# A change to a kernel

A Trainium2 kernel in Tile for eight cores. Each change is traced through the code before it is run; then its result is given, and at the end why.

## The reference

~~~python
import numpy as np
import jax
import jax.numpy as jnp
def _softmax(x, axis=-1):
    return jax.nn.softmax(x, axis=axis)
def _gelu(x):
    return jax.nn.gelu(x, approximate=True)
def _silu(x):
    return jax.nn.silu(x)
def _sigmoid(x):
    return jax.nn.sigmoid(x)
def _layernorm(x, axis=-1, eps=1e-05):
    m = jnp.mean(x, axis=axis, keepdims=True)
    v = jnp.var(x, axis=axis, keepdims=True)
    return (x - m) / jnp.sqrt(v + eps)
def _scatter_add(tgt, idx, src, axis=0):
    return tgt.at[idx].add(src)
def _segment_sum(src, seg, n):
    return jax.ops.segment_sum(src, seg, n)
kernel_name = 'mk_macaron_d1_jaxref_r8_1f7e15'
def setup_float32(seed: int=0):
    np.random.seed(seed)
    _w = jnp.asarray
    def _L0_attn_setup():
        import jax, jax.numpy as jnp
        import numpy as np
        from math import log2, floor
        HEADS = 16
        DIM_HEAD = 64
        SCALE = DIM_HEAD ** (-0.5)
        def _get_slopes(heads):
            def pow2_slopes(n):
                start = 2 ** (-2 ** (-(log2(n) - 3)))
                return [start * start ** i for i in range(n)]
            if log2(heads).is_integer():
                return pow2_slopes(heads)
            c = 2 ** floor(log2(heads))
            return pow2_slopes(c) + pow2_slopes(2 * c)[0::2][:heads - c]
        key = jax.random.key(0)
        k1, k2, k3 = jax.random.split(key, 3)
        b, n, dim = (2, 256, 128)
        inner = HEADS * DIM_HEAD
        x = jax.random.normal(k1, (b, n, dim), dtype=jnp.float32)
        w_qkv = jax.random.normal(k2, (dim, 3 * inner), dtype=jnp.float32) * dim ** (-0.5)
        w_out = jax.random.normal(k3, (inner, dim), dtype=jnp.float32) * inner ** (-0.5)
        b_out = jnp.zeros((dim,), dtype=jnp.float32)
        return {'x': x, 'w_qkv': w_qkv, 'w_out': w_out, 'b_out': b_out}
    _L0_attn_in = _L0_attn_setup()
    def _L0_ffn_setup():
        import jax, jax.numpy as jnp
        import numpy as np
        import math
        BETA = 0.9
        THRESHOLD = 1.0
        NUM_STEPS = 5
        ALPHA = 2.0
        @jax.custom_vjp
        def spike_fn(u):
            return (u > 0).astype(u.dtype)
        def _spike_fwd(u):
            return (spike_fn(u), u)
        def _spike_bwd(u, g):
            s = jnp.pi / 2.0 * ALPHA * u
            return (g * (ALPHA / 2.0) / (1.0 + s * s),)
        spike_fn.defvjp(_spike_fwd, _spike_bwd)
        key = jax.random.key(0)
        k1, k2, k3 = jax.random.split(key, 3)
        n_embd = 128
        x = jax.random.normal(k1, (4, 256, n_embd), dtype=jnp.float32)
        W_fc = jax.random.normal(k2, (4 * n_embd, n_embd), dtype=jnp.float32) / math.sqrt(n_embd)
        W_proj = jax.random.normal(k3, (n_embd, 4 * n_embd), dtype=jnp.float32) / math.sqrt(4 * n_embd)
        return {'x': x, 'W_fc': W_fc, 'W_proj': W_proj}
    _L0_ffn_in = _L0_ffn_setup()
    _d = {'L0_attn_x': _L0_attn_in['x'], 'L0_attn_w_qkv': _L0_attn_in['w_qkv'], 'L0_attn_w_out': _L0_attn_in['w_out'], 'L0_attn_b_out': _L0_attn_in['b_out'], 'L0_ffn_W_fc': _L0_ffn_in['W_fc'], 'L0_ffn_W_proj': _L0_ffn_in['W_proj']}
    _x0 = _d['L0_attn_x']
    _d['L0_attn_x'] = jax.random.normal(jax.random.fold_in(jax.random.key(0), 1), (16, 512, 128), dtype=_x0.dtype)
    del _x0
    return _d
def reference_float32(L0_attn_x, L0_attn_w_qkv, L0_attn_w_out, L0_attn_b_out, L0_ffn_W_fc, L0_ffn_W_proj):
    def _L0_attn_ref(x, w_qkv, w_out, b_out):
        import jax, jax.numpy as jnp
        import numpy as np
        from math import log2, floor
        HEADS = 16
        DIM_HEAD = 64
        SCALE = DIM_HEAD ** (-0.5)
        def _get_slopes(heads):
            def pow2_slopes(n):
                start = 2 ** (-2 ** (-(log2(n) - 3)))
                return [start * start ** i for i in range(n)]
            if log2(heads).is_integer():
                return pow2_slopes(heads)
            c = 2 ** floor(log2(heads))
            return pow2_slopes(c) + pow2_slopes(2 * c)[0::2][:heads - c]
        b, n, _ = x.shape
        qkv = x @ w_qkv
        q, k, v = jnp.split(qkv, 3, axis=-1)
        def to_heads(t):
            return t.reshape(b, n, HEADS, DIM_HEAD).transpose(0, 2, 1, 3)
        q, k, v = map(to_heads, (q, k, v))
        q = q * SCALE
        sim = jnp.einsum('bhid,bhjd->bhij', q, k)
        slopes = jnp.asarray(_get_slopes(HEADS), dtype=sim.dtype)[:, None, None]
        i = jnp.arange(n)
        rel = -jnp.abs(i[None, :] - i[:, None]).astype(sim.dtype)
        sim = sim + rel[None, :, :] * slopes
        causal = jnp.triu(jnp.ones((n, n), dtype=bool), 1)
        mask_value = -jnp.finfo(sim.dtype).max
        sim = jnp.where(causal, mask_value, sim)
        attn = jax.nn.softmax(sim, axis=-1)
        out = jnp.einsum('bhij,bhjd->bhid', attn, v)
        out = out.transpose(0, 2, 1, 3).reshape(b, n, HEADS * DIM_HEAD)
        return out @ w_out + b_out
    def _L0_ffn_ref(x, W_fc, W_proj):
        import jax, jax.numpy as jnp
        import numpy as np
        import math
        BETA = 0.9
        THRESHOLD = 1.0
        NUM_STEPS = 5
        ALPHA = 2.0
        @jax.custom_vjp
        def spike_fn(u):
            return (u > 0).astype(u.dtype)
        def _spike_fwd(u):
            return (spike_fn(u), u)
        def _spike_bwd(u, g):
            s = jnp.pi / 2.0 * ALPHA * u
            return (g * (ALPHA / 2.0) / (1.0 + s * s),)
        spike_fn.defvjp(_spike_fwd, _spike_bwd)
        h = jnp.square(jax.nn.relu(jnp.einsum('bsd,fd->bsf', x, W_fc)))
        y = jnp.einsum('bsf,df->bsd', h, W_proj)
        def step(mem, _):
            reset = jax.lax.stop_gradient(spike_fn(mem - THRESHOLD))
            mem_new = BETA * mem + y - reset * THRESHOLD
            spk = spike_fn(mem_new - THRESHOLD)
            return (mem_new, spk)
        mem0 = jnp.zeros_like(y)
        _, spks = jax.lax.scan(step, mem0, None, length=NUM_STEPS)
        return jnp.sum(spks, axis=0) / NUM_STEPS
    x = L0_attn_x
    x = x + 0.5 * _L0_ffn_ref(_layernorm(x, axis=-1), L0_ffn_W_fc, L0_ffn_W_proj)
    x = x + _L0_attn_ref(_layernorm(x, axis=-1), L0_attn_w_qkv, L0_attn_w_out, L0_attn_b_out)
    x = x + 0.5 * _L0_ffn_ref(_layernorm(x, axis=-1), L0_ffn_W_fc, L0_ffn_W_proj)
    return x
_drawn_inputs = setup_float32
def setup_float32(seed=0):
    import zlib
    import numpy as np
    out = dict(_drawn_inputs(seed))
    spreads = {'L0_attn_b_out': (0.0, 0.1)}
    factors = {}
    for name, (base, spread) in spreads.items():
        noise = np.random.default_rng([zlib.crc32(name.encode()), seed]).standard_normal(out[name].shape)
        drawn = base * np.exp(spread * noise) if base else spread * noise
        out[name] = jnp.asarray(drawn.astype(out[name].dtype))
    for name, factor in factors.items():
        out[name] = (out[name] * factor).astype(out[name].dtype)
    return out
def setup_inputs():
    return {k: jnp.asarray(v).astype(jnp.bfloat16) for k, v in setup_float32(0).items()}
def reference(**inputs):
    out = reference_float32(**{k: v.astype(jnp.float32) for k, v in inputs.items()})
    return jax.tree.map(lambda v: v.astype(jnp.bfloat16), out)
~~~

## The kernel

This version passes the check below. Parts that the changes do not touch are left out, as marked.

~~~python
import math
from contextlib import ExitStack
import numpy as np
import ml_dtypes
import concourse.bass as bass
import concourse.tile as tile
from concourse import mybir
BF = mybir.dt.bfloat16
F32 = mybir.dt.float32
OP = mybir.AluOpType
ACTF = mybir.ActivationFunctionType
NCORES = 8
H = 16
LIM0 = 1.0
DH = 64
D = 128
NTOK = 512
EPS = 1e-5
VW = 66
HV = 4
def input_shard_spec():
    return {"L0_attn_x": (("core_a", "core_b", "hbm"), None, None)}
def _slopes():
    start = 2.0 ** (-(2.0 ** -(math.log2(H) - 3)))
    return [start * start**i for i in range(H)]
def _spikes(y):
    mem, cnt, reset = 0.0, 0, 0.0
    for _ in range(5):
        reset = 1.0 if mem > 1.0 else 0.0
        mem = 0.9 * mem + y - reset
        cnt += 1 if mem > 1.0 else 0
    return cnt
def _lif_thresholds():
    ts = []
    for k in range(1, 6):
        lo, hi = 0.0, 3.0
        for _ in range(80):
            mid = 0.5 * (lo + hi)
            if _spikes(mid) >= k:
                hi = mid
            else:
                lo = mid
        ts.append(hi)
    return ts
def _alibi_weights():
    sl = np.array(_slopes())
    w = np.zeros((128, 4, H))
    jl = np.arange(128)[:, None]
    for jb in range(4):
        w[:, jb, :HV] = np.exp(sl[None, :HV] * (jl - 127) + 40.0)
        w[:, jb, HV:] = np.exp(sl[None, HV:] * (jb * 128 + jl - 511) + 40.0)
    return w
ENG = ("PE", "ACT", "DVE", "POOL")
UNITS = [(0, 0), (0, 1), (1, 0), (1, 1)]
ANY = ["m", "o", "s"]
MASK_DVE = False
SPLIT_A = [False, False, False, False]
FUSED_A = [False, False, False, False]
FUSED_C = [False, False, False, False]
SPLIT_C = [False, False, False, True]
RSTD_ACT = ["a00", "a00n", "a01", "a01n", "a10", "a11", "a10n", "a11n", "c00", "c01", "c10", "c11"]
MERGE_O = False
WARM = 6
SLOTS = {"m": 2, "o": 2, "s": 2, "x": 2, "p": 4, "h": 3, "r": 4, "t": 2}
XN_ACT = []
NORM2 = [[], [], [], []]
READY = {"x0": 2400.0, "x1": 3300.0, "wfc": 2950.0, "ident": 3100.0, "wpj": 3800.0, "wk": 4600.0, "wq": 5400.0, "alibi": 5600.0,
         "wv": 6300.0, **{f"warm{i}": 7000.0 + 650.0 * i for i in range(14)}, "cap": 6500.0, "wout": 7800.0}
SWITCH = 109.0
PRIO = None
PICK = None
class Buf:
    def __init__(self, pools, shape, dt):
        self.pools, self.shape, self.dt = pools, shape, dt
        self.left, self.pool, self.t = 0, None, None
class Op:
    __slots__ = ("alts", "reads", "writes", "bufs", "prio", "cp", "start", "eng", "n", "r")
    def __init__(self, alts, reads, writes, bufs, prio):
        self.alts, self.reads, self.writes, self.bufs, self.prio = alts, reads, writes, bufs, prio
        for b in bufs:
            b.left += 1
def _lat(src, dst):
    if src == dst:
        return {"PE": 0.0, "DVE": 125.0, "ACT": 140.0, "POOL": 100.0}[src]
    return 230.0 if src == "PE" else 190.0
def is_s(o):
    return o.writes[0][0] == "S" and "PE" in o.alts
def plan(ops, ready, slots, prio, pick):
    writer = {}
    for i, o in enumerate(ops):
        o.n, o.r = i, None
        for w in o.writes:
            writer[w] = o
    users = {}
    for o in ops:
        for r in o.reads:
            users.setdefault(r, []).append(o)
    need = {o.n: len({r for r in o.reads if r in writer}) for o in ops}
    topo = [o for o in ops if need[o.n] == 0]
    for o in topo:
# ... lines 101 to 104 left out
    for o in reversed(topo):
        tail = 0.0
        for w in o.writes:
            for v in users.get(w, ()):
                tail = max(tail, v.cp + 150.0)
        o.cp = tail + min(c for c, _ in o.alts.values())
    for o in ops:
        o.prio = prio[o.n] if prio else 15000.0 * o.prio[1] - o.cp
        if pick and pick[o.n] >= 0:
            e = list(o.alts)[pick[o.n]]
            o.alts = {e: o.alts[e]}
    done = {k: (t, None) for k, t in ready.items()}
    missing = {o.n: len({r for r in o.reads if r not in done}) for o in ops}
    free = {e: 0.0 for e in ENG}
    avail = {p: [0.0] * n for p, n in slots.items()}
# ... lines 120 to 125 left out
    def rdy(o, e):
        if o.r is None:
            o.r = {q: max([done[k][0] + (_lat(done[k][1], q) if done[k][1] else 0.0) for k in o.reads], default=0.0) for q in o.alts}
        return o.r[e]
    n_done, last_s = 0, False
    while n_done < len(ops):
        nxt = float("inf")
        progress = False
        for e in ENG:
            if free[e] > t:
                nxt = min(nxt, free[e])
                continue
            first = None
            for o in pend + [None]:
                if e == "PE" and first is not None:
                    if o is None or o.prio > first.prio + 1500.0:
                        o = first
                    elif is_s(o) != last_s:
                        continue
                if o is None:
                    break
                if e not in o.alts:
                    continue
                r = rdy(o, e)
                if r > t:
                    nxt = min(nxt, r)
                    continue
                c = o.alts[e][0]
                better = False
                for e2, (c2, _) in o.alts.items():
                    if e2 != e and max(t, free[e2], rdy(o, e2)) + c2 < t + c - 1:
                        better = True
                if better:
                    continue
                need = [b for b in o.bufs if id(b) not in held]
                pick, ok = {}, True
                used = {}
                for b in need:
                    found = None
                    for p in b.pools:
                        cand = [s for s in range(len(avail[p])) if avail[p][s] <= t and (p, s) not in used]
                        if cand:
                            found = (p, cand[0])
                            break
                        for v in avail[p]:
                            if t < v < float("inf"):
                                nxt = min(nxt, v)
                    if not found:
                        ok = False
                        break
                    used[found] = 1
                    pick[id(b)] = found
                if not ok:
                    continue
                if e == "PE":
                    if first is None and is_s(o) != last_s:
                        first = o
                        continue
                    c += SWITCH if is_s(o) != last_s else 0.0
                    last_s = is_s(o)
# ... lines 186 to 197 left out
                for w in o.writes:
                    done[w] = (t + c, e)
                    for v in users.get(w, ()):
                        missing[v.n] -= 1
                pend = [q for q in pend if q is not o]
                new = {v.n: v for w in o.writes for v in users.get(w, ()) if missing[v.n] == 0 and not hasattr(v, "start")}
                pend = sorted(pend + [v for v in new.values() if v not in pend], key=lambda q: q.prio)
                out.append(o)
                n_done += 1
                progress = True
                nxt = min(nxt, free[e])
                break
        if not progress:
            if nxt == float("inf"):
                raise RuntimeError(f"stuck at {t}: {[(q.reads, q.writes, [b.pools for b in q.bufs], q.alts.keys()) for q in pend][:12]} {avail}")
            t = nxt
    return sorted(out, key=lambda o: (o.start, o.n)), max(free.values())
def kernel(tc, ins, outs):
    nc = tc.nc
    x, wqkv, wout = ins["L0_attn_x"], ins["L0_attn_w_qkv"], ins["L0_attn_w_out"]
    bout, wfc, wproj = ins["L0_attn_b_out"], ins["L0_ffn_W_fc"], ins["L0_ffn_W_proj"]
    out = outs[0]
    thr = _lif_thresholds()
    sl = _slopes()
    aw = _alibi_weights()
    ident_d = nc.inline_tensor(np.eye(128).astype(ml_dtypes.bfloat16), name="ident_c")
    dec = np.zeros((128, 3, HV))
    for d in range(3):
        for h in range(HV):
            dec[:, d, h] = np.exp(-128.0 * (d + 1) * sl[h])
    aw_d = nc.inline_tensor(np.concatenate([aw.reshape(128, 64), dec.reshape(128, 12)], axis=1).astype(np.float32), name="alibi_c")
    ii, jj = np.arange(NTOK)[:, None], np.arange(NTOK)[None, :]
    rel_np = np.where(jj <= ii, jj - ii, -1e30).astype(np.float32).reshape(4, 128, NTOK).transpose(1, 0, 2).reshape(128, -1)
    rel_d = nc.inline_tensor(np.ascontiguousarray(rel_np), name="rel_c")
    slp_d = nc.inline_tensor(np.tile(np.array(sl, np.float32), (128, 1)), name="slopes_c")
    cap_np = np.where(np.arange(128)[None, :] >= np.arange(128)[:, None], 3.0e38, 0.0)
    cap_d = nc.inline_tensor(np.tile(cap_np, (1, 2)).astype(ml_dtypes.bfloat16), name="cap_c")
    pid_groups = [list(range(NCORES))]
    units = UNITS
    last = units[-1]
    with (
        tc.sbuf_pool(name="const", bufs=1) as cp,
        tc.sbuf_pool(name="big", bufs=1) as bp,
        tc.sbuf_pool(name="safe", bufs=1) as sfp,
        ExitStack() as slot_pools,
    ):
        slot = {(p, i): slot_pools.enter_context((tc.psum_pool if p in "mos" else tc.sbuf_pool)(name=f"{p}{i}", bufs=1))
                for p, n in SLOTS.items() for i in range(n)}
        ps_m, ps_s = slot["m", 0], slot["s", 0]
        xs = bp.tile([128, 2, 2, 2, D], BF, name="xs")
        ident = cp.tile([128, 128], BF, name="ident")
        wfc_s = cp.tile([128, 4, D], BF, name="wfc_s")
        wpj_s = cp.tile([128, 512], BF, name="wpj_s")
        wqkv_s = cp.tile([128, 3072], BF, name="wqkv_s")
        alc = cp.tile([128, 76], F32, name="alc")
        cap = cp.tile([128, 2, 128], BF, name="cap")
        wout_s = cp.tile([128, 8, D], BF, name="wout_s")
        bias = cp.tile([1, D], BF, name="bias")
        row1 = cp.tile([1, 128], BF, name="row1")
        mhalf = cp.tile([128, 2], F32, name="mhalf")
        epsc = cp.tile([128, 2], F32, name="epsc")
        alibi = alc[:, 0:64].rearrange("p (a b) -> p a b", b=H)
        decay = alc[:, 64:76].rearrange("p (a b) -> p a b", b=HV)
        nc.scalar.preload_act_table_set("natural_log_exp_and_others")
        nc.sync.dma_start(out=xs[:, 0], in_=x[0].rearrange("(h p k) d -> p h k d", p=128, k=2))
        nc.sync.dma_start(out=wfc_s[:], in_=wfc.rearrange("(p k) d -> p k d", k=4))
        nc.sync.dma_start(out=ident[:], in_=ident_d[:, :])
        nc.sync.dma_start(out=xs[:, 1], in_=x[1].rearrange("(h p k) d -> p h k d", p=128, k=2))
        nc.sync.dma_start(out=wpj_s[:], in_=wproj[:, :])
        for i in (1, 0):
            nc.sync.dma_start(out=wqkv_s[:, i * 1024:(i + 1) * 1024], in_=wqkv[:, i * 1024:(i + 1) * 1024])
        nc.sync.dma_start(out=alc[:], in_=aw_d[:, :])
        nc.sync.dma_start(out=wqkv_s[:, 2048:3072], in_=wqkv[:, 2048:3072])
        if MASK_DVE:
            nc.sync.dma_start(out=cap[:].rearrange("p a b -> p (a b)"), in_=cap_d[:, :])
        nc.sync.dma_start(out=bias[:], in_=bout[:].unsqueeze(0))
        nc.sync.dma_start(out=wout_s[:], in_=wout.rearrange("(k p) d -> p k d", p=128))
        nc.gpsimd.memset(epsc[:, 0:1], EPS)
        nc.gpsimd.memset(epsc[:, 1:2], 100.0 * EPS)
        nc.gpsimd.memset(mhalf[:], -0.5)
        nc.gpsimd.memset(row1[:], 1.0)
        zero = cp.tile([128, 512], BF, name="zero")
        nc.vector.memset(zero[:], 0.0)
        warm = ps_s.tile([128, 512], F32, name="s0")
        for _ in range(WARM):
            nc.tensor.matmul(warm[:], zero[:, 0:128], zero[:], start=True, stop=True)
        wfcT = cp.tile([128, 4, 128], BF, name="wfcT")
        wpjT = cp.tile([128, 4, 128], BF, name="wpjT")
        QT = [bp.tile([128, 8, NTOK], BF, name=f"QT{b}") for b in range(2)]
        KT = [bp.tile([128, 8, NTOK], BF, name=f"KT{b}") for b in range(2)]
        VA = [bp.tile([128, 4, H, VW], BF, name=f"VA{b}") for b in range(2)]
        VX = [[bp.tile([128, 3 - jb, HV, VW], BF, name=f"VX{b}_{jb}") for jb in range(3)] for b in range(2)]
        def per_unit(shape, dt, name):
            return {u: bp.tile(shape, dt, name=f"{name}{u[0]}{u[1]}") for u in units}
        x0 = per_unit([128, 2, D], F32, "x0_")
        x1 = per_unit([128, 2, D], F32, "x1_")
        x2 = per_unit([128, 2, D], F32, "x2_")
        x3 = per_unit([128, 2, D], F32, "x3_")
        xT2 = per_unit([128, 256], BF, "xT2_")
        mine = per_unit([128, 2, D], BF, "mine")
        every = per_unit([128, 8, 2 * D], BF, "every")
        O = per_unit([128, 8, 2, 2, DH], BF, "O")
        RC = per_unit([128, 8, 2, 2, 2], F32, "RC")
        floor = cp.tile([128, 4, H], F32, name="floor")
        viol = cp.tile([128, 4, 2], F32, name="viol")
        fl = cp.tile([128, 4, 2], F32, name="fl")
        ones = cp.tile([128, 1], F32, name="ones")
        fl_mine = cp.tile([1, 8], F32, name="fl_mine")
        fl_every = cp.tile([1, 8, 8], F32, name="fl_every")
        fl_sum = cp.tile([1, 1], F32, name="fl_sum")
        fl_int = cp.tile([1, 1], mybir.dt.int32, name="fl_int")
# ... lines 309 to 312 left out
        def op(prio, alts, reads, writes, bufs=()):
            ops.append(Op(alts, list(reads), list(writes), list(bufs), prio))
        def tl(buf):
            if buf.t is None:
                buf.t = slot[buf.pool].tile(buf.shape, buf.dt, name=f"{buf.pool[0]}{buf.pool[1]}")
            return buf.t
        def copy_alts(fn, act, dve):
            return {"ACT": (act, lambda: fn(nc.scalar.copy)), "DVE": (dve, lambda: fn(nc.vector.tensor_copy))}
        def o_prep():
            for name, srcf, dst in (("wfcT", lambda k: wfc_s[:, k], wfcT), ("wpjT", lambda k: wpj_s[:].rearrange("d (p k) -> d k p", k=4)[:, k], wpjT)):
                pb = Buf(ANY, [128, 4, 128], BF)
                def tr(pb=pb, srcf=srcf):
                    for k in range(4):
                        nc.tensor.transpose(tl(pb)[:, k], srcf(k), ident[:])
                op(("A", 0), {"PE": (430, tr)}, [name[:3], "ident"], [name + "_p"], [pb])
                op(("A", 0), copy_alts(lambda c, pb=pb, dst=dst: c(out=dst[:], in_=tl(pb)[:]), 478, 598), [name + "_p"], [name], [pb])
            for b in range(2):
# ... lines 330 to 333 left out
        def o_warm():
            for i in range(14):
                wb = Buf(["s"], [128, 512], F32)
                op(("G", 0), {"PE": (265, lambda wb=wb: nc.tensor.matmul(tl(wb)[:], zero[:, 0:128], zero[:], start=True, stop=True))},
                   [f"warm{i}"], [f"warmed{i}"], [wb])
        def parts(split):
            return [(0, 1), (1, 2)] if split else [(0, 2)]
        def o_ln(pr, tag, src, eps_i, split, src_keys, dst, nat, pools, slow):
            for k0, k1 in parts(split):
                n = k1 - k0
                key = f"{tag}{k0}{k1}"
                bst, bmv, brs, bxn = (bp.tile(s, t, name=f"{nm}_{key}") for s, t, nm in (
                    ([128, n, 6], F32, "st"), ([128, n, 2], F32, "mv"), ([128, n], F32, "rs"), ([128, n, D], BF, "xn")))
                pb = Buf(pools, [128, n, 128], BF)
                def stats(k0=k0, k1=k1, bst=bst, bmv=bmv):
                    for k in range(k0, k1):
                        nc.vector.bn_stats(out=bst[:, k - k0], in_=src[:, k])
                    for k in range(k0, k1):
                        nc.vector.bn_aggr(out=bmv[:, k - k0], in_=bst[:, k - k0])
                def rstd_pool(bmv=bmv, brs=brs, n=n):
                    nc.gpsimd.tensor_scalar(out=brs[:], in0=bmv[:, :, 1], scalar1=EPS if eps_i == 0 else 100.0 * EPS, scalar2=None, op0=OP.add)
                    nc.gpsimd.tensor_tensor(out=brs[:], in0=brs[:], in1=mhalf[:, 0:n], op=OP.pow)
                def norm(e, k0=k0, k1=k1, bmv=bmv, brs=brs, bxn=bxn):
                    for k in range(k0, k1):
                        e.tensor_scalar(out=bxn[:, k - k0], in0=src[:, k], scalar1=bmv[:, k - k0, 0:1], scalar2=brs[:, k - k0:k - k0 + 1],
                                        op0=OP.subtract, op1=OP.mult)
                def tr(bxn=bxn, pb=pb, n=n):
                    for k in range(n):
                        nc.tensor.transpose(tl(pb)[:, k], bxn[:, k], ident[:])
                def ev(c, pb=pb, k0=k0, k1=k1):
                    if nat:
                        c(out=dst.rearrange("d (p k) -> d k p", k=2)[:, k0:k1], in_=tl(pb)[:])
                    else:
                        c(out=dst[:, k0 * 128:k1 * 128], in_=tl(pb)[:].rearrange("p a b -> p (a b)"))
                op(pr, {"DVE": (203 * n + 200, stats)}, src_keys(k0, k1), [key + "s"])
                def rstd_ln(bmv=bmv, brs=brs):
                    nc.scalar.activation(out=brs[:], in_=bmv[:, :, 1], func=ACTF.Ln, bias=epsc[:, eps_i:eps_i + 1])
                def rstd_exp(brs=brs):
                    nc.scalar.activation(out=brs[:], in_=brs[:], func=ACTF.Exp, scale=-0.5)
# ... lines 373 to 381 left out
                if tag in XN_ACT:
                    bnm = bp.tile([128, n], F32, name=f"nm_{key}")
                    def nm(bmv=bmv, brs=brs, bnm=bnm):
                        nc.vector.scalar_tensor_tensor(out=bnm[:], in0=bmv[:, :, 0], scalar=-1.0, in1=brs[:], op0=OP.mult, op1=OP.mult)
                    def norm_act(k0=k0, k1=k1, bnm=bnm, brs=brs, bxn=bxn):
                        for k in range(k0, k1):
                            nc.scalar.activation(out=bxn[:, k - k0], in_=src[:, k], func=ACTF.Identity, bias=bnm[:, k - k0:k - k0 + 1],
                                                 scale=brs[:, k - k0:k - k0 + 1])
# ... lines 390 to 392 left out
                op(pr, na, xr, [key + "x"])
                op(pr, {"PE": (20 + 55 * n, tr)}, [key + "x", "ident"], [key + "t"], [pb])
                op(pr, copy_alts(ev, 55 + 107 * n, 60 + (133 if nat else 75) * n), [key + "t"], [f"{tag}T{k}" for k in range(k0, k1)], [pb])
        def o_ffn(pr, tag, xT, resid, dst, split, rkeys, pools, fused):
            hB = Buf(["h"], [128, 4, 256], BF)
            for k0, k1 in parts(split):
# ... lines 399 to 401 left out
                for f0, f1 in fs:
                    key = f"{tag}h{k0}{f0}"
                    pb = Buf(pools, [128, f1 - f0, n * 128], F32)
                    def mm(pb=pb, f0=f0, f1=f1, c0=c0, c1=c1):
                        for f in range(f0, f1):
                            nc.tensor.matmul(tl(pb)[:, f - f0], wfcT[:, f], xT[:, c0:c1], start=True, stop=True)
                    def hv(f0=f0, f1=f1, c0=c0, c1=c1):
                        return tl(hB)[:, f0:f1, c0:c1]
                    op(pr, {"PE": (280, mm)}, [f"{tag}T{k}" for k in range(k0, k1)] + ["wfcT"], [key + "m"], [pb])
                    if fused:
                        op(pr, {"DVE": (600, lambda pb=pb, hv=hv: nc.vector.scalar_tensor_tensor(
# ... lines 413 to 420 left out
                def ym(yb=yb, k0=k0, k1=k1):
                    for k in range(k0, k1):
                        for f in range(4):
                            nc.tensor.matmul(tl(yb)[:, k - k0], tl(hB)[:, f, k * 128:(k + 1) * 128], wpjT[:, f], start=f == 0, stop=f == 3)
                key = f"{tag}y{k0}"
                op(pr, {"PE": (264 * n, ym)}, [f"{tag}h{k0}{f0}" for f0, _ in fs] + ["wpjT"], [key + "_0"], [yb, hB])
                for i, t in enumerate(thr):
                    def lif(i=i, t=t, yb=yb, k0=k0, k1=k1):
                        d = dst[:, k0:k1]
                        nc.vector.scalar_tensor_tensor(out=d, in0=tl(yb)[:], scalar=t, in1=resid[:, k0:k1] if i == 0 else d,
                                                       op0=OP.is_gt, op1=OP.add)
                    w = [f"{key}_{i + 1}"] + ([f"{tag}F{k}" for k in range(k0, k1)] if i == 4 else [])
                    op(pr, {"DVE": (70 + 133 * n, lif)}, [f"{key}_{i}"] + (rkeys(k0, k1) if i == 0 else []), w, [yb])
        def o_pre(u, split, pools, fused):
            b, half = u
            pr = ("A", units.index(u))
            t = f"a{b}{half}"
            xu = xs[:, b, half]
            op(pr, {"POOL": (812, lambda: nc.gpsimd.tensor_scalar(out=x0[u][:], in0=xu, scalar1=10.0, scalar2=None, op0=OP.mult)),
                    "ACT": (306, lambda: nc.scalar.mul(out=x0[u][:], in_=xu, mul=10.0))}, [f"x{b}"], [t + "x0"])
            xT = bp.tile([128, 256], BF, name="xT" + t)
            o_ln(pr, t, xu, 0, split, lambda k0, k1: [f"x{b}"], xT, False, pools, True)
            o_ffn(pr, t, xT, x0[u], x1[u], split, lambda k0, k1: [t + "x0"], pools, fused)
            o_ln(("N", pr[1]), t + "n", x1[u], 1, split, lambda k0, k1: [f"{t}F{k}" for k in range(k0, k1)], xT2[u][:], True, pools, True)
        def o_qkv(u, pools):
            b, half = u
            pr = ("Q", units.index(u))
            t = f"a{b}{half}n"
            xk = [t + "T0", t + "T1"]
            for g in range(4):
                for nm, w0, dst in (("q", 0, QT[b]), ("k", 1024, KT[b])):
                    pb = Buf(pools, [128, 2, 256], F32)
                    def mm(pb=pb, g=g, w0=w0):
                        for k in range(2):
                            p = 2 * g + k
                            nc.tensor.matmul(tl(pb)[:, k], wqkv_s[:, w0 + p * 128:w0 + (p + 1) * 128], xT2[u][:], start=True, stop=True)
                    key = f"{nm}{b}{half}{g}"
                    op(pr, {"PE": (263, mm)}, xk + ["w" + nm], [key + "p"], [pb])
                    op(pr, copy_alts(lambda c, pb=pb, dst=dst, g=g: c(out=dst[:, 2 * g:2 * g + 2, half * 256:half * 256 + 256], in_=tl(pb)[:]), 478, 598),
                       [key + "p"], [key], [pb])
                if g % 2 == 0:
                    prv = ("V", pr[1])
                    for k in range(2):
                        jb, vg = 2 * half + k, g // 2
                        pb = Buf(pools, [128, 8, DH], F32)
                        key = f"v{b}{jb}{vg}"
                        op(prv, {"PE": (263, lambda pb=pb, k=k, vg=vg: nc.tensor.matmul(
                            tl(pb)[:].rearrange("p a b -> p (a b)"), xT2[u][:, k * 128:(k + 1) * 128],
                            wqkv_s[:, 2048 + vg * 512:2048 + (vg + 1) * 512], start=True, stop=True))}, xk + ["wv"], [key + "p"], [pb])
                        op(prv, {"DVE": (605, lambda pb=pb, jb=jb, vg=vg: nc.vector.tensor_tensor(
                            out=VA[b][:, jb, 8 * vg:8 * vg + 8, 0:64], in0=tl(pb)[:],
                            in1=alibi[:, jb, 8 * vg:8 * vg + 8].unsqueeze(2).broadcast_to([128, 8, DH]), op=OP.mult))},
                           [key + "p", f"va64_{b}", f"va65_{b}"], [key], [pb])
                        if vg == 0:
                            for d in range(3 - jb):
                                def vx(e, d=d, jb=jb):
                                    e.tensor_tensor(out=VX[b][jb][:, d], in0=VA[b][:, jb, 0:HV, :],
                                                    in1=decay[:, d].unsqueeze(2).broadcast_to([128, HV, VW]), op=OP.mult)
                                op(prv, {"POOL": (585, lambda vx=vx: vx(nc.gpsimd)), "DVE": (340, lambda vx=vx: vx(nc.vector))} if jb + d >= 1 else
                                   {"DVE": (340, lambda vx=vx: vx(nc.vector)), "POOL": (585, lambda vx=vx: vx(nc.gpsimd))}, [key], [f"vx{b}{jb}{d}"])
        def pcol(half, jb, ib):
            if half == 0:
                return (0, {(0, 0): 0, (0, 1): 128, (1, 1): 256}[(jb, ib)])
            return {(3, 3): (0, 0), (0, 2): (0, 128), (0, 3): (0, 256), (2, 2): (1, 0), (2, 3): (1, 128),
                    (1, 2): (1, 256), (1, 3): (1, 384)}[(jb, ib)]
        def o_b(u):
            b, half = u
            pr = ("B", units.index(u))
            if half == 0:
                groups = [[(0, 0, 0, 256), (1, 256, 128, 256)]]
            else:
                groups = [[(3, 0, 384, 512), (0, 128, 256, 512)], [(2, 0, 256, 512), (1, 256, 256, 512)]]
            prev = []
            for p in range(8):
                pt = Buf(["p"], [128, 2, 2, 512], BF)
                for gi, grp in enumerate(groups):
                    n = sum(i1 - i0 for _, _, i0, i1 in grp)
                    sb = Buf(["s"], [128, 2, 512], F32)
                    def smm(sb=sb, grp=grp, p=p):
                        for jb, c, i0, i1 in grp:
                            for e in range(2):
                                nc.tensor.matmul(tl(sb)[:, e, c:c + i1 - i0], KT[b][64 * e:64 * e + 64, p, jb * 128:(jb + 1) * 128],
                                                 QT[b][64 * e:64 * e + 64, p, i0:i1], start=True, stop=True)
                    def ex(sb=sb, pt=pt, n=n, gi=gi):
                        nc.scalar.activation(out=tl(pt)[:, gi, :, 0:n], in_=tl(sb)[:, :, 0:n], func=ACTF.Exp, scale=DH ** -0.5)
                    def mask_pool(pt=pt, gi=gi):
                        for c in ([0, 256] if half == 0 else [0]):
                            v = tl(pt)[:, gi, :, c:c + 128]
                            nc.gpsimd.affine_select(out=v, in_=v, pattern=[[0, 2], [1, 128]], compare_op=OP.is_ge, fill=0.0, base=0,
                                                    channel_multiplier=-1)
                    def mask_dve(pt=pt, gi=gi):
                        for c in ([0, 256] if half == 0 else [0]):
                            v = tl(pt)[:, gi, :, c:c + 128]
                            nc.vector.tensor_tensor(out=v, in0=v, in1=cap[:], op=OP.min)
                    key = f"S{b}{half}{p}{gi}"
                    qk = [f"q{b}{half}{p // 2}", f"k{b}0{p // 2}"] + ([f"k{b}1{p // 2}"] if half else [])
                    op(pr, {"PE": (n / 1.95, smm)}, qk + prev, [key], [sb])
                    prev = [key]
                    op(pr, {"ACT": ((66 + 2 * n) / 1.2, ex)}, [key], [key + "e"], [sb, pt])
                    nm = 2 if half == 0 else 1
                    ma = {"POOL": (352 * nm, mask_pool)}
                    if MASK_DVE:
                        ma["DVE"] = (200 * nm, mask_dve)
                    op(pr, ma, [key + "e"] + (["cap"] if MASK_DVE else []), [key + "m"], [pt])
                j = p % 2 if MERGE_O else 0
                if j == 0:
                    ob = Buf(["o"], [128, 2, 512] if MERGE_O else [128, 1, 512], F32)
                masks = [f"S{b}{half}{p}{gi}m" for gi in range(len(groups))]
                vg = (2 * p) // 8
                def ov(ob=ob):
                    return tl(ob)[:, :, 0:4 * VW].rearrange("p j (k e c) -> p j k e c", k=2, e=2)
                for k in range(2):
                    ib = 2 * half + k
                    def av(k=k, ib=ib, p=p, ov=ov, pt=pt, j=j):
                        o5 = ov()
                        for e in range(2):
                            h = 2 * p + e
                            for jb in range(ib + 1):
                                gi, c = pcol(half, jb, ib)
                                d = ib - jb
                                rhs = VA[b][:, jb, h] if (h >= HV or d == 0) else VX[b][jb][:, d - 1, h]
                                nc.tensor.matmul(o5[:, j, k, e], tl(pt)[:, gi, e, c:c + 128], rhs, start=jb == 0, stop=jb == ib)
                    vk = [f"v{b}{jb}{vg}" for jb in range(ib + 1)]
                    if 2 * p < HV:
                        vk += [f"vx{b}{jb}{ib - jb - 1}" for jb in range(ib)]
                    op(pr, {"PE": (4 + 67 * (ib + 1), av)}, masks + vk, [f"AV{b}{half}{p}{k}"], [ob, pt])
                if MERGE_O and j == 0:
                    continue
                ps = [p - 1, p] if MERGE_O else [p]
                p0, n = ps[0], len(ps)
                avs = [f"AV{b}{half}{q}{k}" for q in ps for k in range(2)]
                outs_ = [f"O{b}{half}{q}" for q in ps]
                def rview(p0=p0, n=n):
                    return RC[u][:, p0:p0 + n]
                if p // len(ps) in NORM2[units.index(u)]:
                    raw = Buf(["x"], [128, n, 2, 2, VW], F32)
                    key = f"raw{b}{half}{p}"
                    def evac(ov=ov, raw=raw):
                        nc.scalar.copy(out=tl(raw)[:], in_=ov())
                    def rec(raw=raw, rview=rview):
                        nc.vector.reciprocal(out=rview(), in_=tl(raw)[:, :, :, :, 64:66])
                    def mul(raw=raw, rview=rview, p0=p0, n=n):
                        nc.gpsimd.tensor_tensor(out=O[u][:, p0:p0 + n], in0=tl(raw)[:, :, :, :, 0:64],
                                                in1=rview()[:, :, :, :, 0:1].broadcast_to([128, n, 2, 2, DH]), op=OP.mult)
# ... lines 565 to 567 left out
                else:
                    def rec(ov=ov, rview=rview):
                        nc.vector.reciprocal(out=rview(), in_=ov()[:, :, :, :, 64:66])
                    def mul(ov=ov, rview=rview, p0=p0, n=n):
                        nc.vector.tensor_tensor(out=O[u][:, p0:p0 + n], in0=ov()[:, :, :, :, 0:64],
                                                in1=rview()[:, :, :, :, 0:1].broadcast_to([128, n, 2, 2, DH]), op=OP.mult)
                    op(pr, {"DVE": (105 + 10 * n, rec)}, avs, [outs_[0] + "r"], [ob])
                    op(pr, {"DVE": (65 + 270 * n, mul)}, [outs_[0] + "r"], outs_, [ob])
            i = units.index(u)
            gt = bp.tile([128, 2, 8, 2], F32, name=f"gt{b}{half}")
            def guard_w():
                for k in range(2):
                    nc.gpsimd.tensor_tensor(out=gt[:, k], in0=RC[u][:, :, k, :, 0],
                                            in1=floor[:, 2 * half + k].rearrange("p (a b) -> p a b", b=2), op=OP.mult)
            def guard_r():
                nc.vector.tensor_reduce(out=viol[:, i, 0:1], in_=gt[:].rearrange("p a b c -> p (a b c)"), axis=mybir.AxisListType.X, op=OP.max)
                nc.vector.tensor_reduce(out=viol[:, i, 1:2], in_=RC[u][:].rearrange("p a b c f -> p (a b c) f")[:, :, 1],
                                        axis=mybir.AxisListType.X, op=OP.min)
# ... lines 586 to 588 left out
        def o_flag():
            def flags():
                nc.vector.tensor_scalar(out=fl[:, :, 0], in0=viol[:, :, 0], scalar1=LIM0, scalar2=None, op0=OP.is_gt)
                nc.vector.tensor_scalar(out=fl[:, :, 1], in0=viol[:, :, 1], scalar1=math.exp(-20.0), scalar2=None, op0=OP.is_lt)
            fb = Buf(ANY, [1, 8], F32)
            op(("G", 4), {"DVE": (200, flags)}, [f"guard{b}{h}" for b, h in units], ["flags"])
            op(("G", 4), {"PE": (100, lambda: nc.tensor.matmul(tl(fb)[:], ones[:], fl[:].rearrange("p a b -> p (a b)"), start=True, stop=True))},
               ["flags"], ["flp"], [fb])
            op(("G", 4), {"DVE": (70, lambda: nc.vector.tensor_copy(out=fl_mine[:], in_=tl(fb)[:]))}, ["flp"], ["flm"], [fb])
            def send():
                cc = main_cc["cc"]
                cc.remote_dma_broadcast_einops(fl_every[:], fl_mine[:], remote_sem=cc.sems[5], repeat="R p f -> S p R f")
                cc.wait_inc(cc.sems[5], 16, acquire=[fl_every[:]])
            op(("G", 4), {"POOL": (80, send)}, ["flm"], ["fls"])
        def o_c(u, tag, split, pools, fused, inc, slow):
            b, half = u
            pr = ("C", units.index(u))
            OB = Buf(["t"], [128, 8, 256], BF)
            zb = Buf(pools, [128, 2, D], F32)
            for g in range(4):
                pb = Buf(pools, [128, 2, 2, 128], BF)
                def tr(pb=pb, g=g):
                    for q in range(2):
                        for k in range(2):
                            nc.tensor.transpose(tl(pb)[:, q, k], O[u][:, 2 * g + q, k].rearrange("p a b -> p (a b)"), ident[:])
                op(pr, {"PE": (265, tr)}, [f"O{b}{half}{2 * g + q}" for q in range(2)], [f"{tag}o{g}p"], [pb])
                op(pr, copy_alts(lambda c, pb=pb, g=g: c(out=tl(OB)[:, 2 * g:2 * g + 2], in_=tl(pb)[:].rearrange("p a b c -> p a (b c)")), 478, 335),
                   [f"{tag}o{g}p"], [f"{tag}o{g}"], [pb, OB])
            def z(gs):
                if gs[0] == 0:
                    for k in range(2):
                        nc.tensor.matmul(tl(zb)[:, k], row1[:], bias[:], start=k == 0, stop=False, skip_group_check=True)
                for p in [2 * g + q for g in gs for q in range(2)]:
                    for k in range(2):
                        nc.tensor.matmul(tl(zb)[:, k], tl(OB)[:, p].rearrange("c (t k) -> c k t", k=2)[:, k], wout_s[:, p],
                                         start=False, stop=p == 7, skip_group_check=True)
            cuts = [[0, 1, 2], [3]] if inc else [[0, 1, 2, 3]]
            for i, gs in enumerate(cuts):
                op(pr, {"PE": (150 + 280 * len(gs), lambda gs=gs: z(gs))}, [f"{tag}o{g}" for g in gs] + ["wout"] + ([f"{tag}z{i - 1}"] if i else []),
                   [f"{tag}z{i}"], [zb, OB])
            zk = f"{tag}z{len(cuts) - 1}"
            for k0, k1 in parts(split):
                op(pr, {"DVE": (70 + 133 * (k1 - k0), lambda k0=k0, k1=k1: nc.vector.scalar_tensor_tensor(
                    out=x2[u][:, k0:k1], in0=tl(zb)[:, k0:k1], scalar=10.0, in1=x1[u][:, k0:k1], op0=OP.mult, op1=OP.add))},
                   [zk], [f"{tag}X{k}" for k in range(k0, k1)], [zb])
            xT = bp.tile([128, 256], BF, name="xT" + tag)
            o_ln(("D", pr[1]), tag, x2[u], 1, split, lambda k0, k1: [f"{tag}X{k}" for k in range(k0, k1)], xT, False, pools, slow)
            o_ffn(("D", pr[1]), tag, xT, x2[u], x3[u], split, lambda k0, k1: [f"{tag}X{k}" for k in range(k0, k1)], pools, fused)
            for k0, k1 in parts(split):
                def sc(k0=k0, k1=k1):
                    nc.scalar.mul(out=mine[u][:, k0:k1], in_=x3[u][:, k0:k1], mul=0.1)
                def sd(k0=k0, k1=k1):
                    nc.vector.tensor_scalar(out=mine[u][:, k0:k1], in0=x3[u][:, k0:k1], scalar1=0.1, scalar2=None, op0=OP.mult)
                op(pr, {"DVE": (65 + 65 * (k1 - k0), sd), "ACT": (95 + 107 * (k1 - k0), sc)}, [f"{tag}F{k}" for k in range(k0, k1)],
                   [f"{tag}M{k}" for k in range(k0, k1)])
            def exchange(cc, sems):
                n = 128 // len(sems)
                mv = mine[u][:].rearrange("p k d -> p (k d)")
                ov = out.rearrange("(r b) (h p k) d -> b h p r (k d)", b=2, h=2, k=2)[b, half]
                for i, sem in enumerate(sems):
                    cc.remote_dma_broadcast_einops(every[u][i * n:(i + 1) * n], mv[i * n:(i + 1) * n], remote_sem=sem, repeat="R p f -> S p R f")
                for i, sem in enumerate(sems):
                    cc.wait_inc(sem, 16, acquire=[every[u][i * n:(i + 1) * n]])
                return [(ov[i * n:(i + 1) * n], every[u][i * n:(i + 1) * n]) for i in range(len(sems))]
            def send():
                cc = main_cc["cc"]
                if cc is not None:
                    i = units.index(u)
                    sto = exchange(cc, cc.sems[0:2] if u == last else [cc.sems[2 + i]])
                else:
                    with tc.collective(replica_groups=pid_groups, shared_outs=[every[u][:]], sems=1) as cc:
                        sto = exchange(cc, cc.sems[0:1])
                for i, (o, e) in enumerate(sto):
                    (nc.scalar if i else nc.sync).dma_start(out=o, in_=e)
            op(pr, {"POOL": (80, send)}, [f"{tag}M{k}" for k in range(2)], [f"{tag}done"])
        def safe_path():
            rel = sfp.tile([128, 4, NTOK], F32, name="rel")
            slp = sfp.tile([128, 8, 2], F32, name="slp")
            nc.sync.dma_start(out=rel[:].rearrange("p a b -> p (a b)"), in_=rel_d[:, :])
            nc.sync.dma_start(out=slp[:].rearrange("p a b -> p (a b)"), in_=slp_d[:, :])
            for b in range(2):
                for jb in range(4):
                    for g in range(2):
                        pv = ps_m.tile([128, 8, DH], F32, name="m0")
                        nc.tensor.matmul(pv[:].rearrange("p a b -> p (a b)"), xT2[(b, jb // 2)][:, (jb % 2) * 128:(jb % 2 + 1) * 128],
                                         wqkv_s[:, 2048 + g * 512:2048 + (g + 1) * 512], start=True, stop=True)
                        nc.vector.tensor_copy(out=VA[b][:, jb, 8 * g:8 * g + 8, 0:64], in_=pv[:])
            for b in range(2):
                with tc.For_i(0, 8, 1) as p:
                    qs, ks = sfp.tile([128, NTOK], BF, name="qs"), sfp.tile([128, NTOK], BF, name="ks")
                    vs = sfp.tile([128, 4, 2, DH], BF, name="vs")
                    os_ = sfp.tile([128, 4, 2, DH], BF, name="os_")
# ... lines 681 to 684 left out
                    for e in range(2):
                        for ib in range(4):
                            n = (ib + 1) * 128
                            sp = ps_s.tile([128, NTOK], F32, name="s0")
                            nc.tensor.matmul(sp[:, 0:n], qs[64 * e:64 * e + 64, ib * 128:(ib + 1) * 128],
                                             ks[64 * e:64 * e + 64, 0:n], start=True, stop=True)
                            s = sfp.tile([128, NTOK], F32, name="s_safe")
                            mx = sfp.tile([128, 2], F32, name="mx")
                            pe = sfp.tile([128, NTOK], BF, name="p_safe")
# ... lines 694 to 701 left out
                            pt = ps_m.tile([128, 4, 128], BF, name="m0")
                            for jb in range(ib + 1):
                                nc.tensor.transpose(pt[:, jb], pe[:, jb * 128:(jb + 1) * 128], ident[:])
                            pts = sfp.tile([128, 4, 128], BF, name="pt_safe")
                            nc.vector.tensor_copy(out=pts[:, 0:ib + 1], in_=pt[:, 0:ib + 1])
                            o = slot["m", 1].tile([128, DH], F32, name="m1")
# ... lines 708 to 734 left out
        E_ = mybir.EngineType
# ... lines 736 to 747 left out
~~~

## The check

Each version is built for the chip and then run in the instruction-level simulator with its race detector on. The run must end, and the outputs must be finite and agree with the reference within bounds. A version can fail by a data race, a semaphore race, a deadlock, NaN or inf, wrong values, a read of memory that it has not written, or a refusal by the build. The simulator fills memory that was never written with NaN and refuses most reads of bytes that still belong to an earlier tile. Tile gives a tile its slot at its first write; tiles of one tag take their slots in the order in which the code first writes them, while other ready work may be reordered; a deadlock over slots is found when the kernel is built. The race detector takes semaphore waits and drains, with what follows from them, as order. Queue order serves between TensorE's matmuls and transposes, except in the row-tile case below; on another engine it does not order a compute instruction's write after an earlier compute instruction's read, whatever the distance. It also counts as data races, when nothing orders them, two engines on one PSUM bank and 32-partition quadrant, reads included; two matmuls from different row tiles of one tiling mode into one bank and quadrant; and two Pool instructions in which different Q7 cores both read or both write the same 16 partitions, the cores being counted from each operand's start partition. A wait on an engine's compute instruction covers its earlier compute instructions. Most reads of SBUF or PSUM bytes last written under another tensor's name are refused, padding included.

## Change 1, to the kernel above

~~~diff
--- before.py
+++ after.py
@@ -54,6 +54,7 @@
 UNITS = [(0, 0), (0, 1), (1, 0), (1, 1)]
 ANY = ["m", "o", "s"]
 MASK_DVE = False
+MASK_PE = [True, True, True, True]
 SPLIT_A = [False, False, False, False]
 FUSED_A = [False, False, False, False]
 FUSED_C = [False, False, False, False]
@@ -65,7 +66,7 @@
 XN_ACT = []
 NORM2 = [[], [], [], []]
 READY = {"x0": 2400.0, "x1": 3300.0, "wfc": 2950.0, "ident": 3100.0, "wpj": 3800.0, "wk": 4600.0, "wq": 5400.0, "alibi": 5600.0,
-         "wv": 6300.0, **{f"warm{i}": 7000.0 + 650.0 * i for i in range(14)}, "cap": 6500.0, "wout": 7800.0}
+         "wv": 6300.0, **{f"warm{i}": 7000.0 + 650.0 * i for i in range(14)}, "cap": 6500.0, "cmask": 6100.0, "wout": 7800.0}
 SWITCH = 109.0
 PRIO = None
 PICK = None
@@ -230,6 +231,14 @@
     rel_np = np.where(jj <= ii, jj - ii, -1e30).astype(np.float32).reshape(4, 128, NTOK).transpose(1, 0, 2).reshape(128, -1)
     rel_d = nc.inline_tensor(np.ascontiguousarray(rel_np), name="rel_c")
     slp_d = nc.inline_tensor(np.tile(np.array(sl, np.float32), (128, 1)), name="slopes_c")
+    cm_np = np.zeros((2, 64, 2, 192))
+    cm_np[:, :, 0, 0:64] = np.eye(64)
+    cm_np[:, :, 1, 64:128] = np.eye(64)
+    cm_np[:, 0, 0, 0:128] = np.arange(128) >= 64
+    cm_np[:, :, :, 128:192] = np.where(np.arange(64)[None, :] < np.arange(64)[:, None], -3.0e38, 0.0)[:, None]
+    cm_np[:, 0, 0, 128:192] = -3.0e38
+    cm_np = cm_np.reshape(128, 384)
+    cm_d = nc.inline_tensor(cm_np.astype(ml_dtypes.bfloat16), name="cmask_c")
     cap_np = np.where(np.arange(128)[None, :] >= np.arange(128)[:, None], 3.0e38, 0.0)
     cap_d = nc.inline_tensor(np.tile(cap_np, (1, 2)).astype(ml_dtypes.bfloat16), name="cap_c")
     pid_groups = [list(range(NCORES))]
@@ -251,6 +260,7 @@
         wqkv_s = cp.tile([128, 3072], BF, name="wqkv_s")
         alc = cp.tile([128, 76], F32, name="alc")
         cap = cp.tile([128, 2, 128], BF, name="cap")
+        cmask = cp.tile([128, 2, 192], BF, name="cmask")
         wout_s = cp.tile([128, 8, D], BF, name="wout_s")
         bias = cp.tile([1, D], BF, name="bias")
         row1 = cp.tile([1, 128], BF, name="row1")
@@ -267,6 +277,7 @@
         for i in (1, 0):
             nc.sync.dma_start(out=wqkv_s[:, i * 1024:(i + 1) * 1024], in_=wqkv[:, i * 1024:(i + 1) * 1024])
         nc.sync.dma_start(out=alc[:], in_=aw_d[:, :])
+        nc.sync.dma_start(out=cmask[:].rearrange("p a b -> p (a b)"), in_=cm_d[:, :])
         nc.sync.dma_start(out=wqkv_s[:, 2048:3072], in_=wqkv[:, 2048:3072])
         if MASK_DVE:
             nc.sync.dma_start(out=cap[:].rearrange("p a b -> p (a b)"), in_=cap_d[:, :])
@@ -492,15 +503,22 @@
                 groups = [[(3, 0, 384, 512), (0, 128, 256, 512)], [(2, 0, 256, 512), (1, 256, 256, 512)]]
             prev = []
             for p in range(8):
+                pe_mask = MASK_PE[units.index(u)]
                 pt = Buf(["p"], [128, 2, 2, 512], BF)
                 for gi, grp in enumerate(groups):
                     n = sum(i1 - i0 for _, _, i0, i1 in grp)
                     sb = Buf(["s"], [128, 2, 512], F32)
-                    def smm(sb=sb, grp=grp, p=p):
+                    diag = [0, 256] if half == 0 else [0]
+                    def smm(sb=sb, grp=grp, p=p, diag=diag, pe_mask=pe_mask):
                         for jb, c, i0, i1 in grp:
                             for e in range(2):
                                 nc.tensor.matmul(tl(sb)[:, e, c:c + i1 - i0], KT[b][64 * e:64 * e + 64, p, jb * 128:(jb + 1) * 128],
-                                                 QT[b][64 * e:64 * e + 64, p, i0:i1], start=True, stop=True)
+                                                 QT[b][64 * e:64 * e + 64, p, i0:i1], start=True, stop=not pe_mask, skip_group_check=pe_mask)
+                            if pe_mask and c in diag:
+                                for g in range(2):
+                                    for e in range(2):
+                                        nc.tensor.matmul(tl(sb)[:, e, c + 64 * g:c + 64 * g + 64], cmask[64 * e:64 * e + 64, g, 0:128],
+                                                         cmask[64 * e:64 * e + 64, g, 128:192], start=False, stop=True, skip_group_check=True)
                     def ex(sb=sb, pt=pt, n=n, gi=gi):
                         nc.scalar.activation(out=tl(pt)[:, gi, :, 0:n], in_=tl(sb)[:, :, 0:n], func=ACTF.Exp, scale=DH ** -0.5)
                     def mask_pool(pt=pt, gi=gi):
@@ -514,9 +532,11 @@
                             nc.vector.tensor_tensor(out=v, in0=v, in1=cap[:], op=OP.min)
                     key = f"S{b}{half}{p}{gi}"
                     qk = [f"q{b}{half}{p // 2}", f"k{b}0{p // 2}"] + ([f"k{b}1{p // 2}"] if half else [])
-                    op(pr, {"PE": (n / 1.95, smm)}, qk + prev, [key], [sb])
+                    op(pr, {"PE": (n / 1.95 + (56 * len(diag) if pe_mask else 0), smm)}, qk + prev + (["cmask"] if pe_mask else []), [key], [sb])
                     prev = [key]
-                    op(pr, {"ACT": ((66 + 2 * n) / 1.2, ex)}, [key], [key + "e"], [sb, pt])
+                    op(pr, {"ACT": ((66 + 2 * n) / 1.2, ex)}, [key], [key + "e"] + ([key + "m"] if pe_mask else []), [sb, pt])
+                    if pe_mask:
+                        continue
                     nm = 2 if half == 0 else 1
                     ma = {"POOL": (352 * nm, mask_pool)}
                     if MASK_DVE:
~~~

### Trace

1. Hunks in order.
- `MASK_PE` adds one flag per unit, all True.
- `READY` gains a planner time for key `"cmask"`.
- `cm_np` is a (2, 64, 2, 192) constant, reshaped to (128, 384) and stored as bf16 in DRAM tensor `cmask_c`.
- Tile `cmask` is [128, 2, 192] BF in the const pool, 768 bytes per partition.
- One sync DMA fills it between `alc` and the V weights.
- `smm` in `o_b` changes `stop`, sets `skip_group_check`, and adds four mask matmuls per diagonal block into the `s` tile (two PSUM banks).
- The `ex` op now also writes key `...m`, and `continue` drops the Pool mask op on `pt`.

2. Who writes `cmask` before it is read? `nc.sync.dma_start(out=cmask[:].rearrange("p a b -> p (a b)"), in_=cm_d[:, :])` writes 2*192 = 384 elements on 128 partitions. `cm_d` is [128, 384]. Row 64*e+k, column 192*g+col holds `cm_np[e, k, g, col]`, which is what `cmask[64 * e:64 * e + 64, g, ...]` reads. The DMA is traced before every matmul, so the read-after-write dependency is recorded on the tile. The whole tile is written, under its own name.

3. Is the mask the right one? Score tiles have key j on partitions (from KT as stationary operand) and query i along columns. The mask must hit i < j and spare i >= j. A matmul gives out[m, n] = sum over k of lhsT[k, m] * rhs[k, n].
- g=0 covers columns 0..63. For k=1..63 the stationary row is the identity, so partition m=k receives -3e38 where n < m. Partition m=1 gets it at n=0 only; m=63 gets it at n=0..62.
- Row k=0 of g=0 is overwritten by `np.arange(128) >= 64`, so it contributes 0 to m<64 and 1 to m>=64. Its moving row is all -3e38. Partitions 64..127 are therefore fully masked for queries 0..63, and partition 0 gets nothing, as it should.
- g=1 covers columns 64..127. The identity sits in stationary columns 64..127. Partition 64+k gets -3e38 where n < k, that is i < j. Partitions 0..63 get zero. The k=0 overwrite names g index 0 only, and for g=1 the k=0 moving row is all zeros.
The right-hand side of the broadcast has shape (64, 1, 64), which spreads over e and g correctly. The mask is exact.

4. Can an element receive -3e38 twice and reach -inf? For g=0, m<64, only k=m has a nonzero stationary value. For m>=64 only k=0 has one. For g=1 only k=m-64 has one. The column ranges of g=0 and g=1 are disjoint. The other products are 0 * -3e38 = -0, not NaN. 3e38 is below the bf16 maximum of about 3.39e38, and adding a small score keeps it finite. After `scale=DH ** -0.5` = 0.125 the exponent is -3.75e37, whose exp is 0. No infinity appears.

5. Do the mask matmuls accumulate? The Trainium skill's PSUM page says a matmul with `first_mm` clears the bits of its whole bank over the written quadrants, and a later one without it adds where the bit is set. Half 0, p=0:
- jb=0, c=0: `start=True` on bank e, columns 0..255, sets those bits. Masks at columns 0..63 and 64..127 with `start=False` add.
- jb=1, c=256: `start=True` clears bank e's bits but keeps the data in columns 0..255, then writes 256..383. Masks at 256..319 and 320..383 find bits set and add.
The masks of jb=0 are issued before the clear by jb=1, because the `if pe_mask and c in diag` block is inside the `jb` loop. No later matmul touches columns 0..255. Had the masks followed the whole group, the first block would have been overwritten; it is not.

6. Half 1: group 0 is jb=3 at c=0 (queries 384..511, keys 384..511, diagonal) and jb=0 at c=128 (not diagonal). Group 1 is jb=2 at c=0 (queries 256..511, so its first 128 columns are the diagonal) and jb=1 at c=256. `diag` = [0] picks exactly jb=3 and jb=2. Each is masked before the next `start=True`. `pcol` gives (3,3) as (0,0) and (2,2) as (1,0), in agreement. The last trip, p=7, differs only in the KT/QT index.

7. Do two row tiles meet in one bank? The tile is [128, 2, 512] F32, so `e` selects a 2 KiB bank. Scores for e use partitions 64e..64e+63, and masks for e use `cmask[64 * e:64 * e + 64, ...]`, the same row tile with the same 64-row, 128-column shape. Bank 0 sees only row tile 0 and bank 1 only row tile 64 within the tile. The loop order g, then e, alternates tiles but never swaps banks. Between accumulating matmuls of one row tile, TensorE completes matmuls in program order. No conflict arises.

8. Stop flags: off-diagonal columns such as 128..255 of half 0 are left with `stop=False`. Does the read by `ex` return wrong data? The PSUM page says `last_mm` has no observable effect and permits a synchronised read of a partial sum. All these matmuls and the masks carry `skip_group_check`, already used in `z`. The dependency of `ex` on all writers of the tile is tracked by Tile. The printed lines contain nothing that refuses it; a rule about an unstopped group would be the only residue.

9. Operand legality: the stationary operand is [64, 128] and the moving one [64, 64], both bf16 with start partition 0 or 64. The output is 64 fp32 columns inside one bank: largest end is 256+128 = 384 < 512. Element alignment holds.

10. The removed Pool op: who orders `av` against `pt` now? `av` reads bytes last written by `ex` on ACT, another engine, and Tile adds that wait. In-place `affine_select` on Pool is gone, so no Pool access to `pt` remains. Columns read by `av` are all inside 0:n: half 0 reaches 384 = n; half 1 group 0 reaches 384 = n; group 1 reaches 512 = n.

11. Does the planner lose a key? `masks` lists `...m`, and `ex` writes `[key + "e"] + [key + "m"]`, so each AV op's missing count falls once per gi. Key `...e` has no user, which `users.get(w, ())` tolerates. `"cmask"` is in `READY`, thus in `done`. `is_s` tests `writes[0][0] == "S"` with "PE" in alts, so `ex` is not mistaken for a score op. `continue` ends only the gi loop body, whose remainder was the mask op. `plan` is partly left out, but `pt` now has one fewer user per gi, counted from each op's `bufs`, so `left` stays consistent.

12. Do late bindings break? `smm` binds `sb`, `grp`, `p`, `diag` and `pe_mask` as defaults; `g` and `e` are local loops. Slots: the `s` and `p` buffers keep shape and pools, and the `p` lifetime gets shorter. The new schedule is made by the same slot-holding planner, so no circular hold follows from these lines. Sends still depend on `{tag}M{k}` and wait on their own semaphores. The growth of 768 bytes is small.

13. Weighing: the riskiest new access is the `start=False` mask accumulation beside a second `start=True` in the same bank. It is closed by the placement of the mask block inside the `jb` loop, and the row-tile risk is closed by `cmask[64 * e:...]` pairing with bank `e`. The unstopped groups and the shifted schedule are small residues. The forecast is a pass.

Verdict before the run: it passes the check (chance of passing: 88 in 100).

### Result

The version passed the check.

## Why change 1 passed

A near version gave wrong values:

~~~text
AssertionError: relative error 1.796706e-01 > 2e-2
assert 0.17967056116352645 < 0.02
~~~

From that version to this one:

~~~diff
--- before.py
+++ after.py
@@ -515,6 +515,5 @@
                                 nc.tensor.matmul(tl(sb)[:, e, c:c + i1 - i0], KT[b][64 * e:64 * e + 64, p, jb * 128:(jb + 1) * 128],
                                                  QT[b][64 * e:64 * e + 64, p, i0:i1], start=True, stop=not pe_mask, skip_group_check=pe_mask)
-                        if pe_mask:
-                            for c in diag:
+                            if pe_mask and c in diag:
                                 for g in range(2):
                                     for e in range(2):
~~~

The easiest place to break is the order of mask and score matmuls inside one bank. Half 0 writes keys 0 to 127 at columns 0 to 255, then keys 128 to 255 at columns 256 to 383, each with `start=True` in bank `e`. By the Trainium skill's PSUM page, that second start clears the written-bits of the whole bank but keeps its data. A later matmul without start overwrites where the bit is clear.

`if pe_mask and c in diag:` stands inside `for jb, c, i0, i1 in grp:`, so each block's masks are added while its bits are set.

The near version ran `for c in diag:` after the whole group. At c=0 the masks met cleared bits and replaced the scores by 0 or -3e38. This hit the diagonal blocks of query blocks 0, 2 and 3. Block 1, at c=256, followed the last start and still accumulated. Unmasked entries became exp(0) = 1, which is finite and still causal but without the q·k term. That fits `relative error 1.796706e-01 > 2e-2` with no NaN. The rule comes from the skill page, and the differing lines tie the message to it.

On a chip. No chip run of this version is shown, and a pass in the simulator leaves that open.

The trace in hindsight. Step 5 decided it: it placed the masks before the next clear and named the failure that the near version then showed. Steps 3, 4, 6, 7 and 10 recount correctly: the single -3e38 per masked element, the `pcol` offsets, one row tile per bank, and the ends 384, 384 and 512. The run settles the doubt of step 8, since the build and simulator accept columns left with `stop=False` under `skip_group_check`. It also settles the slot doubt in steps 11 and 12, which rested partly on `plan`, whose slot-release lines are left out.

To carry over. When a second matmul is added to accumulate onto one of several blocks in a PSUM bank, check that no other block's `start=True` on the same bank and quadrants is issued between the block's first matmul and the added one.
